# A change to a kernel

A Trainium2 kernel in raw Bass. Each change is traced through the code before it is run; then its result is given, and at the end why.

## The inputs

The reference program's inputs, by name, type and shape:

~~~text
x: float32 [2, 512, 1024]
ctx_4096: float32 [2, 1024, 1024]
g_xattn: float32 [2]
g_ffn: float32 [2]
L0_xattn_x1_scale: float32 [1]
L0_xattn_x1_zp: float32 [1]
L0_xattn_x2_scale: float32 [1]
L0_xattn_x2_zp: float32 [1]
L0_ffn_W_org: float32 [1024, 1024]
L0_ffn_lora_down: float32 [8, 1024, 64]
L0_ffn_lora_up: float32 [8, 64, 1024]
L0_ffn_lora_keys: float32 [8, 128]
L0_ffn_Wq: float32 [128, 1024]
L1_xattn_Wq: float32 [1024, 1024]
L1_xattn_Wk: float32 [1024, 256]
L1_xattn_Wv: float32 [1024, 256]
L1_xattn_Wo: float32 [1024, 1024]
L1_ffn_gate_w: float32 [1025, 3]
L1_ffn_gate_b: float32 [3]
L1_ffn_w1: float32 [3, 1024, 1024]
L1_ffn_b1: float32 [3, 1024]
L1_ffn_w2: float32 [3, 1024, 1024]
L1_ffn_b2: float32 [3, 1024]
~~~

## The kernel

This version passes the check below. Parts that the changes do not touch are left out, as marked.

~~~python
from contextlib import ExitStack
import numpy as np
import concourse.bass as bass
from concourse import mybir
F32 = mybir.dt.float32
BF16 = mybir.dt.bfloat16
I32 = mybir.dt.int32
ALU = mybir.AluOpType
ACT = mybir.ActivationFunctionType
AX = mybir.AxisListType
P = 128
B, S, D = 2, 512, 1024
SC = 1024
KT = D // P
TT = B * S // P
TB = S // P
HALF = 512
E_LORA, R_LORA, K_LORA = 8, 64, 128
ER = E_LORA * R_LORA
JT = ER // P
HEADS, KV_HEADS, HD = 32, 8, 32
REP = HEADS // KV_HEADS
KVD = KV_HEADS * HD
GROUPS = B * KV_HEADS
STEPS = REP * SC // P
EXPERTS, TOPK = 3, 2
# ... lines 27 to 29 left out
MID = 128.0
QMAX = 255.0
EPS = 1e-5
WT_LAYOUT = [("kv", 4), ("down", 4), ("org", 8), ("up", 4), ("q", 8), ("o", 8)]
N_WT = sum(n for _, n in WT_LAYOUT)
WT_AT = {name: sum(n for _, n in WT_LAYOUT[:i]) for i, (name, _) in enumerate(WT_LAYOUT)}
# ... lines 36 to 46 stand in the diff
Q_S = 4
Q_EARLY = 2
Q_TURN = 14
Q_KEYS = 3
LEAD = 20
# ... lines 52 to 58 left out
def scores_in(item):
    n, count = B * KT - Q_S, STEPS + LEAD
    return range(count * (item - Q_S) // n, count * (item - Q_S + 1) // n) if item >= Q_S else range(0)
def scores_at(step):
    return range(step + STEPS + LEAD, min(step + STEPS + LEAD + 1, GROUPS * STEPS))
def s_bank(u):
    return (0, 1, 5 if u < STEPS + LEAD else 7)[u % 3]
# ... lines 66 to 69 left out
def ds(i, n):
    return bass.ds(i * n, n)
# ... lines 72 to 75 left out
def build(nc, x, ctx_nat, ctx_t, wts, lora_q, lora_keys, scalars, gate_w, w1, b1, w2, b2, out):
    with ExitStack() as ctx:
        def sb(name, shape, dt):
            return ctx.enter_context(nc.sbuf_tensor(name, shape, dt))
        def sem(name):
            return ctx.enter_context(nc.semaphore(name))
        X = sb("X", [P, TT * D], F32)
        XTh = sb("XTh", [P, KT * TT * P], BF16)
        XTl = sb("XTl", [P, KT * TT * P], BF16)
        R = [sb(f"R{i}", [P, KT * D], BF16) for i in range(6)]
        V = sb("V", [P, B * KT * KVD], F32)
        stage_pair = sb("stage_pair", [P, 2 * D], F32)
        stage_w = [stage_pair[:, i * D:(i + 1) * D] for i in range(2)]
# ... lines 89 to 91 left out
        identb = sb("identb", [P, P], BF16)
        onesf = sb("onesf", [P, P], F32)
        onesb = sb("onesb", [P, P], BF16)
        zero = sb("zero", [P, 1], F32)
        sc = sb("sc", [P, N_SC], F32)
        rs1 = sb("rs1", [P, 1], F32)
        rs2 = sb("rs2", [P, 1], F32)
        tg = sb("tg", [P, 4], F32)
        qc = sb("qc", [P, 8], F32)
# ... lines 101 to 108 left out
        keys = sb("keys", [P, E_LORA], F32)
# ... lines 110 to 116 left out
        gwf = sb("gwf", [P, KT * EXPERTS], F32)
        gwh = sb("gwh", [P, KT * EXPERTS], BF16)
        gwl = sb("gwl", [P, KT * EXPERTS], BF16)
        b1t = sb("b1t", [P, EXPERTS * KT], F32)
# ... lines 121 to 133 left out
        kv_h, kv_l = R[0][:, 0:half_r], R[0][:, half_r:]
        down_h, down_l = R[0][:, 0:half_r], R[0][:, half_r:]
        ct_h, ct_l = R[2], R[3]
        Q2 = [R[4], R[5]]
        XQ = XTl
# ... lines 139 to 149 left out
        o_h, o_l = R[2], R[3]
# ... lines 151 to 161 left out
        eo = [xn[1][:, 0:HALF], xn[1][:, HALF:]]
        junk = V[:, 0:D // 2].bitcast(BF16)
        stage_e = stage_w + stage_c
        bank = [ctx.enter_context(nc.psum_tensor(f"bank{i}", [P, HALF], F32)) for i in range(8)]
        bank_b = [b[:, :].bitcast(BF16) for b in bank]
        k_scr = nc.dram_tensor("k_scr", [B, 2, KVD, SC], BF16, kind="Internal").ap()
        q_scr = nc.dram_tensor("q_scr", [KT, B, 2, P, S], BF16, kind="Internal").ap()
        const_in = sem("const_in")
        w_in = [sem(f"w_in{i}") for i in range(RING_E)]
# ... lines 171 to 176 stand in the diff
        madeb = sem("madeb")
        qc_step = sem("qc_step")
        tg_done = sem("tg_done")
        c_act = sem("c_act")
        c_clip = sem("c_clip")
        c_done = sem("c_done")
# ... lines 183 to 190 left out
        kv_step = sem("kv_step")
# ... lines 192 to 194 left out
        k_lo = sem("k_lo")
        v_act = sem("v_act")
        v_dve = sem("v_dve")
# ... lines 198 to 203 left out
        nat_mm = sem("nat_mm")
        x_up = sem("x_up")
# ... lines 206 to 227 left out
        s_max = sem("s_max")
# ... lines 229 to 244 left out
        o_lo = sem("o_lo")
# ... lines 246 to 266 left out
        def o_cols(g):
            b, kv = divmod(g, KV_HEADS)
            return slice(kv * D + b * S, kv * D + (b + 1) * S)
        def W1_N(s):
            return N_WT + 2 * KT * s
        def expert_in(n):
            m = n - N_WT
            i = m % RING_E
# ... lines 275 to 284 stand in the diff
                        sp.wait_ge(wt_done, n - 1)
                    sp.dma_start(stage_w[n % 2][:, :], wts[n]).then_inc(w_in[n % 2], 16)
            def load_context(count):
                for _ in range(count):
                    n = loaded[0]
                    loaded[0] += 1
                    if n >= RING:
                        sp.wait_ge(c_done, n - RING + 1)
                    kind, b, k = CHUNKS[n]
                    sp.dma_start(ring[n % RING], (ctx_t if kind == "T" else ctx_nat)[b, k]).then_inc(c_in[n % RING], 16)
# ... lines 295 to 306 stand in the diff
            load_weights(WT_AT["kv"] + 3, 1)
            for t in range(3, TT):
                load_context(1)
                load_x(t)
            def keys_out(b):
                sp.wait_ge(k_lo, 4 * (b + 1))
                for part, src in enumerate(kb[b]):
                    sp.dma_start(k_scr[b, part].rearrange("(c p) s -> p c s", c=2),
                                 src.rearrange("p (c s) -> p c s", c=2)).then_inc(k_out, 16)
            load_context(RING)
            keys_out(0)
            load_context(len(CHUNKS) - loaded[0])
            load_weights(WT_AT["down"], 2)
            sp.wait_ge(c_done, len(CHUNKS))
            sp.dma_start(LQW[:, :], lora_q).then_inc(lqw_in, 16)
            keys_out(1)
            load_weights(WT_AT["down"] + 2, 2)
            load_weights(WT_AT["org"], 8)
            load_weights(WT_AT["up"], 4)
            load_weights(WT_AT["q"], 8)
            def queries_out(b, c):
                sp.wait_ge(q_lo, KT * b + c + 1)
# ... lines 329 to 331 left out
            def keys_in(g):
                b, kv = divmod(g, KV_HEADS)
# ... lines 334 to 336 left out
            def queries_in(g):
                b, kv = divmod(g, KV_HEADS)
# ... lines 339 to 384 left out
            for s in range(SLOTS):
# ... lines 386 to 390 left out
                sp.dma_start(b2b[:, :], b2[bass.ds(e, 1), :].to_broadcast([P, D])).then_inc(b2_in, 16)
# ... lines 392 to 395 left out
            sp.wait_ge(x_out, 16 * TT)
        @block.gpsimd
        def _(pool):
            pool.memset(zero[:, :], 0.0).then_inc(made, 1)
# ... lines 400 to 404 left out
            def split(n, stage, hi, lo):
                pool.wait_ge(w_in[stage], 16 * ((n - stage) // 2 + 1) if isinstance(n, int) else 8 * n - 8 * stage + 16)
                pool.tensor_tensor(hi, stage_w[stage][:, :], zero[:, :].to_broadcast([P, D]), ALU.add).then_inc(wt_hi, 1)
                pool.wait_ge(wt_hi, n + 1)
                pool.tensor_tensor(lo, stage_w[stage][:, :], hi, ALU.subtract).then_inc(wt_done, 1)
            def split_group(name, hi, lo):
                first, count = WT_AT[name], dict(WT_LAYOUT)[name]
                with pool.Fori(0, count // 2) as i:
# ... lines 413 to 419 stand in the diff
                for t in range(b * TB, (b + 1) * TB):
                    pool.wait_ge(x_row, t + 1)
                    xt = X[:, t * D:(t + 1) * D]
                    pool.tensor_tensor(xt, xt, CB[:, b, :], ALU.add).then_inc(x_pre, 1)
            def split_down(i):
                split(WT_AT["down"] + i, i % 2, down_h[:, ds(i, D)], down_l[:, ds(i, D)])
# ... lines 426 to 430 left out
            pool.tensor_tensor(lqw_h, LQW[:, :], zero[:, :].to_broadcast([P, KT * P]), ALU.add).then_inc(lqw_hi, 1)
            pool.wait_ge(lqw_hi, 1)
            pool.tensor_tensor(lqw_l, LQW[:, :], lqw_h, ALU.subtract).then_inc(lqw_done, 1)
            split_down(2)
            split_down(3)
            split_group("org", org_h, org_l)
# ... lines 437 to 442 left out
            def stage_values(g):
                if g >= 2:
                    pool.wait_ge(pv_mm, KT * (g - 1))
                b, kv = divmod(g, KV_HEADS)
# ... lines 447 to 456 left out
            def divided_lo(g):
                cols = o_cols(g)
# ... lines 459 to 481 left out
            for g in range(GROUPS - 2, GROUPS):
                divide(g)
                divided_lo(g)
            for n in range(N_WT, N_WT + 2 * KT * SLOTS):
                hi, lo = ((w1_h, w1_l), (w2_h, w2_l))[(n - N_WT) // KT % 2]
                cols = ds((n - N_WT) % KT, D)
                if n < W1_N(1):
                    pool.wait_ge(ew_act, n - N_WT + 1)
                else:
                    pool.wait_ge(ew_hi, n - W1_N(1) + 1)
                pool.tensor_tensor(lo[:, cols], stage_e[(n - N_WT) % RING_E][:, :], hi[:, cols],
                                   ALU.subtract).then_inc(wt_done, 1)
        @block.tensor
        def _(pe):
            pe.wait_ge(madeb, 2)
            def triple(outs, ah, al, bh, bl, first, last):
                for a, bs in ((ah, bh), (ah, bl), (al, bh)):
                    for o, m in zip(outs, bs):
# ... lines 500 to 516 stand in the diff
                                       stop=False, skip_group_check=True)
# ... lines 518 to 532 stand in the diff
                    for k in range(KT):
                        mm = pe.matmul(bank[4 + h][:, :], onesb[:, :],
                                       Q2[b][:, k * D + h * HALF:k * D + (h + 1) * HALF], start=k == 0, stop=k == KT - 1)
                mm.then_inc(cs_mm, 1)
            def turn_quantised(t):
                if t >= 2:
                    pe.wait_ge(xq_t, t - 1)
                for k in range(KT):
                    mm = pe.transpose(bank_b[6 + t % 2][:, k * P:(k + 1) * P], XQ[:, t * D + k * P:t * D + (k + 1) * P],
                                      identb[:, :])
                mm.then_inc(xq_turned, 1)
            def pair(m):
                return bank[2 * (m % 2)], bank[2 * (m % 2) + 1]
            def turn_behind(n, par):
                pe.wait_ge(xn_done, TT + n + 1)
                pe.wait_ge(t_lo, 2 * n)
                for k in range(KT):
                    mm = pe.transpose(bank[4 + k // 4][:, (k % 4) * P:(k % 4 + 1) * P], xn[par][:, k * P:(k + 1) * P],
                                      identf[:, :])
                mm.then_inc(turned, 1)
            def quantised_tile(t):
# ... lines 554 to 556 left out
                for h in range(2):
                    for k in range(KT):
                        mm = pe.matmul(pair(t)[h][:, :], XTh[:, k * D + t * P:k * D + (t + 1) * P],
# ... lines 560 to 562 left out
            def lora_query(b):
                pe.wait_ge(t_lo, 2 * TB * (b + 1))
                for k in range(KT):
                    r = slice(k * D + b * S, k * D + (b + 1) * S)
                    w = slice(k * P, (k + 1) * P)
                    mm = triple([bank[LQ_BANK[b]][:, :]], lqw_h[:, w], lqw_l[:, w], [XTh[:, r]], [XTl[:, r]],
# ... lines 569 to 577 left out
            def lora_hidden(u):
                b, j = divmod(u, JT)
                for k in range(KT):
                    mm = triple([bank[H_BANK[u]][:, :]], down_h[:, k * ER + j * P:k * ER + (j + 1) * P],
# ... lines 582 to 635 left out
            def token_tile(m, t, par, w_h, w_l, lora):
                pe.wait_ge(x_up, 2 * (m - 1))
                outs = [bank[2 * par][:, :], bank[2 * par + 1][:, :]]
                for k in range(KT):
                    cols = bass.ds(k * D + t * P, P)
                    mm = triple(outs, XTh[:, cols], XTl[:, cols],
# ... lines 642 to 644 left out
                if lora:
                    if isinstance(t, int) and t == 0:
                        pe.wait_ge(h_lo, B * JT)
                    for j in range(JT):
                        cols = bass.ds(j * D + t * P, P)
                        mm = triple(outs, HT_h[:, cols], HT_l[:, cols],
# ... lines 651 to 666 left out
            def query_item(item, steps=()):
# ... lines 668 to 670 left out
                for k in range(KT):
# ... lines 672 to 677 left out
                    mm = triple([bank[Q_BANKS[item % 4]][:, :]], q_h[:, w], q_l[:, w], [XTh[:, r]], [XTl[:, r]],
# ... lines 679 to 697 left out
            def max_rows(g):
                pe.wait_ge(mx_done, g + 1)
                if g > 0:
                    pe.wait_ge(exp_done, STEPS * (g - 1) + TURN_AT - 1)
                pe.transpose(bank[turn_bank(g)][0:ROWS, 0:P], mxc[:, :], identf[:, :]).then_inc(nm_turned, 1)
            def over_keys(out_bank, weights, probs, first, last):
                for h in range(REP):
                    mm = pe.matmul(out_bank[h * HD:(h + 1) * HD, :], weights, probs[:, h * S:(h + 1) * S],
                                   start=first, stop=last)
                return mm
            def weigh(g, kt):
                pe.wait_ge(exp_done, STEPS * g + REP * (kt + 1))
# ... lines 710 to 714 left out
                          kt == KT - 1).then_inc(pv_mm, 1)
            def total(g, j):
                pe.wait_ge(ps_sum[j], 16 * (g + 1))
                if j == 0 and g > 0:
                    pe.wait_ge(sum_out, g)
# ... lines 720 to 725 stand in the diff
                    for u in scores_at(STEPS * g + t):
                        if u % STEPS == 0:
                            loaded(u // STEPS)
                        score_step(u)
                    if t == 0:
                        pe.wait_ge(row_in, 32 * (g + 1))
                    turning = g + 1 < GROUPS and t > TURN_AT
                    if turning and t == TURN_AT + 3:
                        pe.wait_ge(row_lo, g + 2)
                    elif STEPS * g + t >= 3:
                        pe.wait_ge(exp_done, STEPS * g + t - (1 if turning and t < TURN_AT + 3 else 2))
                    pe.matmul(bank[t_bank(g, t)][:, :], KS[g % 3][0:98, kt * P:(kt + 1) * P],
                              QS[g % 3][0:98, h * S:(h + 1) * S], start=True, stop=True).then_inc(st_mm, 1)
                    if g + 1 < GROUPS and t == TURN_AT:
                        max_rows(g + 1)
                    if t % 4 == 2:
                        if t > 4:
                            weigh(g, t // 4 - 1)
                        elif g > 0:
# ... lines 745 to 750 stand in the diff
                if item == Q_TURN:
                    max_rows(0)
                query_item(item, scores_in(item))
            pe.wait_ge(q_lo, B * KT)
# ... lines 755 to 771 stand in the diff
                pe.wait_ge(t_lo, 2 * (2 * TT + TB * (b + 1)))
                pe.wait_ge(rt_read, b)
                for t in range(b * TB, (b + 1) * TB):
                    for k in range(KT):
                        cols = slice(k * D + t * P, k * D + (t + 1) * P)
                        e3 = slice(k * EXPERTS, (k + 1) * EXPERTS)
                        mm = triple([bank[6][:, t * EXPERTS:(t + 1) * EXPERTS]], XTh[:, cols], XTl[:, cols],
                                    [gwh[:, e3]], [gwl[:, e3]], k == 0, k == KT - 1)
                mm.then_inc(lg_mm, 1)
# ... lines 781 to 794 stand in the diff
            for t in range(2, TB):
                output_tile(t)
                turn(t - 1)
            pe.wait_ge(o_lo, GROUPS)
            output_tile(TB)
            turn(TB - 1)
            output_tile(TB + 1)
            gate_logits(0)
            turn(TB)
            output_tile(TB + 2)
            turn(TB + 1)
            output_tile(TB + 3)
            turn(TB + 2)
            def hidden_tile(s, b, f):
                pe.wait_ge(act_done, KT * s + (f - 3))
                for k in range(KT):
                    if f == 0:
                        pe.wait_ge(wt_done, W1_N(s) + (k + 1))
                    cols = bass.ds(b * S + k * D, S)
                    w = slice(k * D + f * P, k * D + (f + 1) * P)
                    mm = triple([bank[f % 4][:, :]], w1_h[:, w], w1_l[:, w], [XTh[:, cols]], [XTl[:, cols]],
# ... lines 816 to 820 left out
            def second_layer(s):
                for i in range(TB):
# ... lines 823 to 828 left out
                    outs = [bank[4 + 2 * (i % 2)][:, :], bank[5 + 2 * (i % 2)][:, :]]
                    for f in range(KT):
# ... lines 831 to 833 left out
                        cols = slice(f * S + i * P, f * S + (i + 1) * P)
                        mm = triple(outs, HT_h[:, cols], HT_l[:, cols],
# ... lines 836 to 839 left out
            for k in range(KT):
                pe.wait_ge(wt_done, W1_N(0) + k + 1)
                for f in range(4):
                    if k == 0 and f % 2 == 0:
                        pe.wait_ge(x_up, 6 * TT - 2 + f)
                    w = slice(k * D + f * P, k * D + (f + 1) * P)
                    mm = triple([bank[f][:, :]], w1_h[:, w], w1_l[:, w], [XTh[:, k * D:k * D + S]],
                                [XTl[:, k * D:k * D + S]], k == 0, k == KT - 1)
                    if k == KT - 1:
                        mm.then_inc(a_mm, 1)
# ... lines 850 to 856 left out
            second_layer(1)
            with pe.Fori(TOPK, SLOTS) as s:
                first_layer(s, 1)
                second_layer(s)
# ... lines 861 to 868 stand in the diff
                if kind == "T":
                    if b == 1:
                        act.wait_ge(kv_step, k + 1)
                    act.activation(ct_h[:, k * D:(k + 1) * D], ring[n % RING], ACT.Copy).then_inc(c_act, 1)
                else:
                    act.activation(ring[n % RING], ring[n % RING], ACT.Identity, bias=sc[:, SC_Z2:SC_Z2 + 1],
                                   scale=rs2[:, 0:1]).then_inc(c_act, 1)
            def root(n, par):
                act.wait_ge(ln_step, 8 * n + 4)
                act.activation(lnv[par][:, 1:2], lnv[par][:, 0:1], ACT.Sqrt).then_inc(ln_sd, 1)
            def scale_x(t):
                act.wait_ge(xn_done, t + 1)
                act.activation(xn[t % 2][:, :], xn[t % 2][:, :], ACT.Identity, bias=sc[:, SC_Z1:SC_Z1 + 1],
                               scale=rs1[:, 0:1]).then_inc(xq_sc, 1)
            def row_sum(t):
                act.wait_ge(xq_done, t + 1)
                if t > 0:
                    act.wait_ge(rowq_done, t)
                act.activation(junk_q, XQ[:, t * D:(t + 1) * D], ACT.Copy, accum_out=rowq[:, t:t + 1]).then_inc(rowq_done, 1)
            def kv_out(b):
                act.wait_ge(kv_step, KT * (b + 1))
                for i in (0, 1, 2, 3, 4, 5) if b == 0 else (4, 5, 0, 1, 2, 3):
                    if i < 4:
                        act.activation(kb[b][0][:, i * HALF:(i + 1) * HALF], bank[i][:, :], ACT.Copy).then_inc(k_hi, 1)
                    else:
                        at_v = b * KT * KVD + (i - 4) * HALF
                        act.activation(V[:, at_v:at_v + HALF], bank[i][:, :], ACT.Copy).then_inc(v_act, 1)
            def add_rows(t):
                act.wait_ge(rterm_done, 1)
                act.activation(X[:, t * D:(t + 1) * D], X[:, t * D:(t + 1) * D], ACT.Identity,
                               bias=rterm[:, t:t + 1]).then_inc(x_row, 1)
            def quantised_out(t):
# ... lines 901 to 926 stand in the diff
                    act.activation(junk, xn[par][:, :], ACT.Abs, accum_out=rowabs[:, t:t + 1]).then_inc(abs_done, 1)
                before_turn()
                act.wait_ge(turned, n + 1)
                for i in range(2):
                    act.activation(xt_tile(XTh, t, i), bank[4 + i][:, :].rearrange("p (k n) -> p k n", k=4),
                                   ACT.Copy).then_inc(t_hi, 1)
            def normalise_all(n0, sums):
                with act.Fori(0, TT // 2) as i:
                    for j in range(2):
                        normalise(2 * i + (n0 + j), 2 * i + j, j, sums)
            def scale_rows(t):
                root(TT + t, t % 2)
# ... lines 939 to 995 left out
            def exp_group(g):
                for t in range(STEPS):
# ... lines 998 to 1002 left out
                    act.activation(PB[kt % 4][:, h * S:(h + 1) * S], bank[t_bank(g, t)][:, :], ACT.Exp,
                                   scale=float(HD) ** -0.5).then_inc(exp_done, 1)
                    if g + 1 < GROUPS and t == TURN_AT:
# ... lines 1006 to 1012 left out
            act.wait_ge(nat_mm, 2 * TT)
# ... lines 1014 to 1017 left out
                if item >= 4:
                    act.wait_ge(q_out[item % 4], 32 * (item // 4))
                act.activation(qb_h[:, (item % 4) * S:(item % 4 + 1) * S], bank[Q_BANKS[item % 4]][:, :],
                               ACT.Copy).then_inc(q_hi, 1)
            for g in range(GROUPS):
# ... lines 1023 to 1028 stand in the diff
                for c in range(first, first + count):
                    landed, n_landed = expert_in(N_WT + c)
                    act.wait_ge(landed, n_landed)
# ... lines 1032 to 1038 stand in the diff
            act.wait_ge(p_add, KT // 2 * GROUPS)
            for t, before, after in ((TT - 3, (0, 2), (2, 2)), (TT - 2, (4, 2), (6, 1)), (TT - 1, (7, 1), (8, 4))):
                normalise(2 * TT + t, t, t % 2, True, lambda before=before: weights_hi(*before))
                weights_hi(*after)
            reg = act.alloc_register("expert_act")
            for s in range(SLOTS):
# ... lines 1045 to 1047 left out
                for e, func in enumerate((ACT.Tanh, ACT.Gelu, ACT.Silu)):
                    with act.If_eq(reg, e):
                        for f in range(KT):
# ... lines 1051 to 1053 left out
                            act.activation(hid[:, f * S:(f + 1) * S], bank[f % 4][:, :], func,
                                           bias=b1t[:, e * KT + f:e * KT + f + 1]).then_inc(act_done, 1)
# ... lines 1056 to 1061 left out
                    for t in range(b * TB, (b + 1) * TB):
                        act.wait_ge(x_fin, 2 * (TB * s + t - b * TB + 1))
                        act.dma_start(out[t], X[:, t * D:(t + 1) * D]).then_inc(x_out, 16)
        @block.vector
        def _(dve):
# ... lines 1067 to 1088 stand in the diff
                dve.wait_ge(c_act, n + 1)
                if kind == "T":
                    dve.tensor_tensor(ct_l[:, cols], ring[n % RING], ct_h[:, cols], ALU.subtract).then_inc(c_done, 1)
                else:
# ... lines 1093 to 1103 stand in the diff
                dve.wait_ge(ln_step, 8 * n + 3)
                dve.tensor_scalar(v[:, 0:1], mv[par][:, 1:2], EPS, None, ALU.add).then_inc(ln_step, 1)
            def root_inverse(n, par):
                v = lnv[par]
                dve.wait_ge(ln_sd, n + 1)
                dve.reciprocal(v[:, 2:3], v[:, 1:2]).then_inc(ln_step, 1)
                dve.wait_ge(ln_step, 8 * n + 5)
                dve.tensor_scalar(v[:, 3:4], v[:, 2:3], v[:, 2:3], v[:, 0:1], ALU.mult, ALU.mult).then_inc(ln_step, 1)
                dve.wait_ge(ln_step, 8 * n + 6)
                dve.tensor_scalar(v[:, 4:5], v[:, 3:4], -0.5, 1.5, ALU.mult, ALU.add).then_inc(ln_step, 1)
                dve.wait_ge(ln_step, 8 * n + 7)
                dve.tensor_scalar(v[:, 5:6], v[:, 4:5], v[:, 2:3], None, ALU.mult).then_inc(ln_step, 1)
                dve.wait_ge(ln_step, 8 * n + 8)
            def apply(n, xt, par, free):
                v = lnv[par]
                root_inverse(n, par)
                free()
                dve.tensor_scalar(xn[par][:, :], xt(None), mv[par][:, 0:1], v[:, 5:6], ALU.subtract,
                                  ALU.mult).then_inc(xn_done, 1)
            def clip_round(buf, dst, clip, n, done):
                dve.tensor_scalar(buf, buf, 0.0, QMAX, ALU.max, ALU.min).then_inc(clip, 1)
                dve.wait_ge(clip, n + 1)
                dve.tensor_scalar(dst, buf, MAGIC, MAGIC + MID, ALU.add, ALU.subtract).then_inc(done, 1)
            def normalise(n, xt, par, free):
                statistics(n, xt, par)
                apply(n, xt, par, free)
            def x_tile(t):
                return lambda h: X[:, t * D:(t + 1) * D] if h is None else X[:, t * D + h * HALF:t * D + (h + 1) * HALF]
            def quantise_x(t):
# ... lines 1133 to 1161 stand in the diff
                dve.wait_ge(cs_mm, b + 1)
                for h in range(2):
                    dve.tensor_scalar(CB[:, b, h * HALF:(h + 1) * HALF], bank[4 + h][:, :], qc[:, 3:4], None,
                                      ALU.mult).then_inc(cb_done, 1)
            def lo_parts(n, t):
                for i in range(2):
                    dve.wait_ge(t_hi, 2 * n + (i + 1))
                    dve.tensor_tensor(xt_tile(XTl, t, i), bank[4 + i][:, :].rearrange("p (k n) -> p k n", k=4),
                                      xt_tile(XTh, t, i), ALU.subtract).then_inc(t_lo, 1)
            def quantised_update(t):
                dve.wait_ge(x_pre, t + 1)
                dve.wait_ge(nat_mm, t + 1)
                for h in range(2):
                    xh = X[:, t * D + h * HALF:t * D + (h + 1) * HALF]
                    dve.scalar_tensor_tensor(out=xh, in0=bank[2 * (t % 2) + h][:, :], scalar=qc[:, 6:7], in1=xh,
                                             op0=ALU.mult, op1=ALU.add).then_inc(x_up, 1)
# ... lines 1178 to 1186 stand in the diff
            def lora_mean(b):
                dve.wait_ge(lq_mm, b + 1)
                dve.tensor_reduce(lq[:, b:b + 1], bank[LQ_BANK[b]][:, :], AX.X, ALU.add).then_inc(co_step, 1)
            def lora_shares(b):
                c = [coef[0:1, i, ds(b, E_LORA)] for i in range(4)]
# ... lines 1192 to 1196 left out
                dve.tensor_scalar(c[2], s8, m, None, ALU.subtract).then_inc(co_step, 1)
                dve.wait_ge(co_exp, b + 1)
                dve.tensor_reduce(total, c[1], AX.X, ALU.add).then_inc(co_step, 1)
                dve.wait_ge(co_step, 6 * b + 4)
                dve.reciprocal(inverse, total).then_inc(co_step, 1)
                dve.wait_ge(co_step, 6 * b + 5)
                dve.tensor_scalar(c[3], c[1], inverse, None, ALU.mult).then_inc(co_step, 1)
                dve.wait_ge(bc_mm, b + 1)
                for i in range(2):
                    rows = slice(i * R_LORA, (i + 1) * R_LORA)
                    dve.tensor_copy(cvec[rows, ds(b, JT)], bank[LQ_BANK[b]][rows, E_LORA + i:2 * E_LORA:2]).then_inc(cv_done, 1)
                dve.wait_ge(cv_done, 2 * (b + 1))
            def hidden_lo(u):
                b, j = divmod(u, JT)
                cols = slice(j * D + b * S, j * D + (b + 1) * S)
# ... lines 1212 to 1253 left out
            def invert(g, quarter):
                cols = slice(quarter * S // 4, (quarter + 1) * S // 4)
# ... lines 1256 to 1283 left out
            for item in range(B * KT):
# ... lines 1285 to 1288 left out
                cols = slice((item % 4) * S, (item % 4 + 1) * S)
# ... lines 1290 to 1408 left out
            for s in range(SLOTS):
# ... lines 1410 to 1416 left out
                for f in range(KT):
                    if s > 0 and f + ahead < KT:
                        weight_hi(W1_N(s) + KT + f + ahead)
                    cols = slice(f * S, (f + 1) * S)
# ... lines 1421 to 1485 left out
~~~

## The check

Each version is built for the chip and then run in the instruction-level simulator with its race detector on. The run must end, and the outputs must be finite and agree with the reference within bounds. A version can fail by a data race, a semaphore race, a deadlock, NaN or inf, wrong values, a read of memory that it has not written, or a refusal by the build. The simulator fills memory that was never written with NaN and refuses most reads of bytes that still belong to an earlier tile.

## Change 1, to the kernel above

~~~diff
--- before.py
+++ after.py
@@ -36,11 +36,12 @@
 SC_S1, SC_Z1, SC_S2, SC_Z2, SC_GX, SC_GF, SC_GB, SC_GL = 0, 1, 2, 3, 4, 6, 8, 11
 N_SC = 14
 RING_E = 4
-CHUNKS = [("T", 0, k) for k in range(KT)] + [("T", 1, 0), ("T", 1, 1)]
+CHUNKS = [("T", 0, k) for k in range(KT)] + [("T", 1, 0), ("T", 1, 1), ("T", 1, 2)]
 for _k in range(KT):
-    CHUNKS += [("N", *divmod(2 * _k + j, KT)) for j in range(2)] + ([("T", 1, _k + 2)] if _k + 2 < KT else [])
+    CHUNKS += [("N", *divmod(2 * _k + j, KT)) for j in range(2)] + ([("T", 1, _k + 3)] if _k + 3 < KT else [])
 RING = 6
 CH0 = 2
+WARM = 60
 H_BANK = (7, 6, 7, 6, 1, 6, 7, 2)
 LQ_BANK = (6, 0)
 Q_BANKS = (6, 7, 2, 3)
@@ -171,6 +172,8 @@
         c_in = [sem(f"c_in{i}") for i in range(RING)]
         x_in = [sem(f"x_in{i}") for i in range(TT)]
         lqw_in = sem("lqw_in")
+        w_first = sem("w_first")
+        kv_first = sem("kv_first")
         wt_hi = sem("wt_hi")
         wt_done = sem("wt_done")
         made = sem("made")
@@ -275,10 +278,6 @@
             return w_in[i], 16 * (m // RING_E + 1) + (8 * N_WT if i < 2 else 0)
         @block.sync
         def _(sp):
-            sp.dma_start(sc[:, :], scalars.to_broadcast([P, N_SC])).then_inc(const_in, 16)
-            sp.dma_start(keys[:, :], lora_keys).then_inc(const_in, 16)
-            sp.dma_start(gwf[:, :], gate_w).then_inc(const_in, 16)
-            sp.dma_start(b1t[:, :], b1).then_inc(const_in, 16)
             def load_weights(first, count):
                 for n in range(first, first + count):
                     if n >= 2:
@@ -295,12 +294,19 @@
             def load_x(t):
                 sp.dma_start(X[:, t * D:(t + 1) * D], x[t]).then_inc(x_in[t], 16)
             loaded = [0]
-            load_weights(WT_AT["kv"], 1)
-            load_context(2)
+            sp.dma_start(stage_w[0][:, 0:HALF], wts[0][:, 0:HALF]).then_inc(w_first, 16)
+            load_context(1)
+            sp.dma_start(stage_w[0][:, HALF:D], wts[0][:, HALF:D]).then_inc(w_in[0], 16)
+            load_context(1)
+            load_x(0)
             load_weights(WT_AT["kv"] + 1, 1)
-            load_x(0)
-            load_context(2)
+            load_context(1)
+            sp.dma_start(sc[:, :], scalars.to_broadcast([P, N_SC])).then_inc(const_in, 16)
+            sp.dma_start(keys[:, :], lora_keys).then_inc(const_in, 16)
+            sp.dma_start(gwf[:, :], gate_w).then_inc(const_in, 16)
+            sp.dma_start(b1t[:, :], b1).then_inc(const_in, 16)
             load_x(1)
+            load_context(1)
             load_weights(WT_AT["kv"] + 2, 1)
             load_context(1)
             load_x(2)
@@ -413,7 +419,19 @@
                     for j in range(2):
                         at_col = bass.ds(i * (2 * D) + j * D, D)
                         split(first + 2 * i + j, j, hi[:, at_col], lo[:, at_col])
-            split_group("kv", kv_h, kv_l)
+            for i in range(2):
+                half = ds(i, HALF)
+                pool.wait_ge((w_first, w_in[0])[i], 16)
+                pool.tensor_tensor(kv_h[:, half], stage_w[0][:, half], zero[:, :].to_broadcast([P, HALF]),
+                                   ALU.add).then_inc((kv_first, wt_hi)[i], 1)
+                if i == 0:
+                    pool.wait_ge(kv_first, 1)
+                else:
+                    pool.wait_ge(wt_hi, 1)
+                pool.tensor_tensor(kv_l[:, half], stage_w[0][:, half], kv_h[:, half],
+                                   ALU.subtract).then_inc((kv_first, wt_done)[i], 1)
+            for n in range(1, 4):
+                split(n, n % 2, kv_h[:, ds(n, D)], kv_l[:, ds(n, D)])
             pool.wait_ge(kv_step, B * KT)
             def add_columns(b):
                 pool.wait_ge(cb_done, 2 * (b + 1))
@@ -500,17 +518,29 @@
                         mm = pe.matmul(o, a, m, start=first and a is ah and bs is bh,
                                        stop=last and a is al)
                 return mm
-            def kv_tile(k, first):
+            def kv_tile(k, first, again, begin=False):
                 def c(t, n0, n):
                     return t[:, k * D + n0:k * D + n0 + n]
                 def w(t, n0, n):
                     return t[:, k * HALF + n0:k * HALF + n0 + n]
                 for m in range(2):
+                    if again:
+                        pe.wait_ge(k_lo, 2 * (m + 1))
                     for a, r in ((kv_h, ct_h), (kv_h, ct_l), (kv_l, ct_h)):
+                        if begin and m == 0:
+                            if a is kv_l:
+                                pe.wait_ge(kv_first, 2)
+                            elif r is ct_l:
+                                pe.wait_ge(c_done, 1)
+                            else:
+                                pe.wait_ge(kv_first, 1)
+                                pe.wait_ge(c_act, 1)
                         for h in range(2):
                             mm = pe.matmul(bank[2 * m + h][:, :], w(a, m * P, P), c(r, h * HALF, HALF),
                                            start=first and a is kv_h and r is ct_h, stop=False, skip_group_check=True)
                 for t in range(KT):
+                    if again and t % 2 == 0:
+                        pe.wait_ge((v_act, v_dve)[t // 4], t // 2 % 2 + 1)
                     for a, r in ((ct_h, kv_h), (ct_h, kv_l), (ct_l, kv_h)):
                         mm = pe.matmul(bank[4 + t // 2][:, (t % 2) * KVD:(t % 2 + 1) * KVD], c(a, t * P, P),
                                        w(r, KVD, KVD), start=first and t % 2 == 0 and a is ct_h and r is kv_h,
@@ -518,15 +548,16 @@
                 return mm
             def keys_values(b):
                 for k in range(KT):
-                    if b == 0:
-                        pe.wait_ge(wt_done, k // 2 + 1)
-                    pe.wait_ge(c_done, CHUNKS.index(("T", b, k)) + 1)
-                    mm = kv_tile(k, k == 0)
+                    begin = b == 0 and k == 0
+                    if not begin:
+                        if b == 0:
+                            pe.wait_ge(wt_done, k // 2 + 1)
+                        pe.wait_ge(c_done, CHUNKS.index(("T", b, k)) + 1)
+                    mm = kv_tile(k, k == 0, b > 0 and k == 0, begin)
                     mm.then_inc(kv_step, 1)
+            for _ in range(WARM):
+                pe.matmul(bank[7][:, 0:P], identb[:, :], identb[:, :], start=True, stop=True)
             keys_values(0)
-            pe.wait_ge(k_lo, 4)
-            pe.wait_ge(v_act, 2)
-            pe.wait_ge(v_dve, 2)
             keys_values(1)
             def column_sums(b):
                 for h in range(2):
@@ -720,6 +751,30 @@
                 over_keys(bank[6], onesf[:, 0:HD], PS[2 * j], j == 0, j == 1).then_inc(one_mm, 1)
             def loaded(g):
                 pe.wait_ge(qk_in[g % 3], 96 * (g // 3 + 1))
+            def output_part(t, k, first, last):
+                outs = [bank[2 * (t % 2)][:, :], bank[2 * (t % 2) + 1][:, :]]
+                cols = slice(k * D + t * P, k * D + (t + 1) * P)
+                a = (XTh, XTh, XTl)
+                b = (o_h, o_l, o_h)
+                for n in range(first, last):
+                    h, i = n % 2, n // 2
+                    mm = pe.matmul(outs[h], a[i][:, cols], b[i][:, k * D + h * HALF:k * D + (h + 1) * HALF],
+                                   start=k == 0 and i == 0, stop=k == KT - 1 and i == 2)
+                return mm
+            def output_tile(t):
+                pe.wait_ge(x_up, 2 * (2 * TT + t - 1))
+                for k in range(KT):
+                    mm = output_part(t, k, 0, 6)
+                mm.then_inc(nat_mm, 1)
+            def output_step(n):
+                if n == 0:
+                    pe.wait_ge(wt_done, N_WT)
+                    pe.wait_ge(o_lo, KV_HEADS)
+                    pe.wait_ge(x_up, 2 * (2 * TT - 1))
+                    pe.wait_ge(s_max, STEPS * GROUPS)
+                mm = output_part(0, n // 6, n % 6, n % 6 + 1)
+                if n == 6 * KT - 1:
+                    mm.then_inc(nat_mm, 1)
             def group(g):
                 for t in range(STEPS):
                     kt, h = divmod(t, REP)
@@ -745,6 +800,8 @@
                             weigh(g - 1, KT - 1)
                     if g > 0 and t in TOTAL_AT:
                         total(g - 1, TOTAL_AT.index(t))
+                    if STEPS * g + t >= STEPS * GROUPS - 6 * KT:
+                        output_step(STEPS * g + t - (STEPS * GROUPS - 6 * KT))
             for item in range(Q_EARLY, B * KT):
                 if item == Q_S:
                     pe.wait_ge(t_lo, 4 * TT)
@@ -755,17 +812,6 @@
             pe.wait_ge(minus_row, 3)
             for g in range(GROUPS):
                 group(g)
-            def output_tile(t):
-                m = 2 * TT + t
-                pe.wait_ge(x_up, 2 * (m - 1))
-                outs = [bank[2 * (t % 2)][:, :], bank[2 * (t % 2) + 1][:, :]]
-                for k in range(KT):
-                    cols = slice(k * D + t * P, k * D + (t + 1) * P)
-                    mm = triple(outs, XTh[:, cols], XTl[:, cols],
-                                [o_h[:, k * D + h * HALF:k * D + (h + 1) * HALF] for h in range(2)],
-                                [o_l[:, k * D + h * HALF:k * D + (h + 1) * HALF] for h in range(2)],
-                                k == 0, k == KT - 1)
-                mm.then_inc(nat_mm, 1)
             def turn(t):
                 turn_behind(2 * TT + t, t % 2)
             def gate_logits(b):
@@ -781,14 +827,10 @@
                 pe.wait_ge(am_done, 4 * (b + 1))
                 pe.matmul(bank[7][:, b * 2 * TB:(b + 1) * 2 * TB], onesf[:, :],
                           AM[:, b, :, :].rearrange("p a t -> p (a t)"), start=True, stop=True).then_inc(as_mm, 1)
-            pe.wait_ge(wt_done, N_WT)
-            pe.wait_ge(o_lo, KV_HEADS)
-            pe.wait_ge(s_max, STEPS * GROUPS)
             weigh(GROUPS - 1, KT - 1)
+            output_tile(1)
             total(GROUPS - 1, 0)
-            output_tile(0)
             total(GROUPS - 1, 1)
-            output_tile(1)
             pe.wait_ge(o_out, GROUPS)
             pe.wait_ge(sum_out, GROUPS)
             turn(0)
@@ -861,8 +903,6 @@
         @block.scalar
         def _(act):
             act.sem_inc(abs_done, 1)
-            act.wait_ge(const_in, 64)
-            act.activation(tg[:, :], sc[:, SC_GX:SC_GX + 4], ACT.Tanh).then_inc(tg_done, 1)
             def chunk(n):
                 kind, b, k = CHUNKS[n]
                 act.wait_ge(c_in[n % RING], 16 * (n // RING + 1))
@@ -901,26 +941,51 @@
                 act.wait_ge(xq_turned, t + 1)
                 act.activation(per_tile(XTh)[:, :, t * P:(t + 1) * P],
                                bank_b[6 + t % 2].rearrange("p (k n) -> p k n", k=KT), ACT.Copy).then_inc(xq_t, 1)
-            act.wait_ge(qc_step, 2)
             for n in range(CH0):
                 chunk(n)
-            for t in range(TT):
+            act.wait_ge(const_in, 64)
+            act.activation(tg[:, :], sc[:, SC_GX:SC_GX + 4], ACT.Tanh).then_inc(tg_done, 1)
+            act.wait_ge(qc_step, 2)
+            for t in range(4):
                 root(t, t % 2)
                 chunk(CH0 + t)
                 scale_x(t)
                 if t > 0:
                     row_sum(t - 1)
-            row_sum(TT - 1)
+            chunk(6)
+            root(4, 0)
+            scale_x(4)
+            row_sum(3)
+            chunk(7)
+            chunk(8)
+            root(5, 1)
+            scale_x(5)
+            row_sum(4)
+            chunk(9)
             kv_out(0)
+            chunk(10)
+            root(6, 0)
+            scale_x(6)
+            row_sum(5)
+            for n in (11, 12, 13):
+                chunk(n)
+            root(7, 1)
+            scale_x(7)
+            row_sum(6)
+            chunk(14)
+            chunk(15)
+            row_sum(7)
             act.wait_ge(rowq_done, TT)
-            for i, n in enumerate(range(CH0 + TT, len(CHUNKS))):
+            chunk(16)
+            for i, n in enumerate(range(17, len(CHUNKS))):
                 chunk(n)
-                if i % 2 == 1 and 3 <= i < 3 + 2 * TT:
-                    add_rows(i // 2 - 1)
+                if i % 2 == 0:
+                    add_rows(i // 2)
             kv_out(1)
             act.wait_ge(c_done, len(CHUNKS))
-            def normalise(n, t, par, sums, before_turn=lambda: None):
-                root(n + TT, par)
+            def normalise(n, t, par, sums, before_turn=lambda: None, rooted=False):
+                if not rooted:
+                    root(n + TT, par)
                 if sums:
                     act.wait_ge(xn_done, TT + n + 1)
                     act.wait_ge(abs_done, t + 1)
@@ -1023,6 +1088,7 @@
                 exp_group(g)
             outputs_out(GROUPS - 1)
             divided_hi(GROUPS - 2)
+            root(3 * TT, 0)
             sums_out(GROUPS - 1)
             act.wait_ge(vs_done, GROUPS)
             def weights_hi(first, count):
@@ -1032,7 +1098,7 @@
                     act.activation((w1_h, w2_h)[c // KT][:, ds(c % KT, D)], stage_e[c % RING_E][:, :],
                                    ACT.Copy).then_inc(ew_act, 1)
             for t in range(TT - 3):
-                normalise(2 * TT + t, t, t % 2, True)
+                normalise(2 * TT + t, t, t % 2, True, rooted=t == 0)
                 if t == 0:
                     divided_hi(GROUPS - 1)
             act.wait_ge(pv_mm, KT * GROUPS)
@@ -1067,22 +1133,6 @@
             dve.wait_ge(made, 4)
             dve.tensor_copy(identb[:, :], identf[:, :]).then_inc(madeb, 1)
             dve.tensor_copy(onesb[:, :], onesf[:, :]).then_inc(madeb, 1)
-            dve.wait_ge(const_in, 64)
-            dve.reciprocal(rs1[:, :], sc[:, SC_S1:SC_S1 + 1]).then_inc(qc_step, 1)
-            dve.reciprocal(rs2[:, :], sc[:, SC_S2:SC_S2 + 1]).then_inc(qc_step, 1)
-            dve.tensor_copy(gwh[:, :], gwf[:, :]).then_inc(qc_step, 1)
-            dve.wait_ge(qc_step, 3)
-            dve.tensor_tensor(gwl[:, :], gwf[:, :], gwh[:, :], ALU.subtract).then_inc(qc_step, 1)
-            dve.wait_ge(tg_done, 1)
-            dve.tensor_tensor(qc[:, 0:1], sc[:, SC_S1:SC_S1 + 1], sc[:, SC_S2:SC_S2 + 1], ALU.mult).then_inc(qc_step, 1)
-            dve.tensor_scalar(qc[:, 1:2], sc[:, SC_Z1:SC_Z1 + 1], -1.0, MID, ALU.mult, ALU.add).then_inc(qc_step, 1)
-            dve.tensor_scalar(qc[:, 2:3], sc[:, SC_Z2:SC_Z2 + 1], -1.0, MID, ALU.mult, ALU.add).then_inc(qc_step, 1)
-            dve.wait_ge(qc_step, 7)
-            dve.tensor_scalar(qc[:, 6:7], qc[:, 0:1], tg[:, 0:1], None, ALU.mult).then_inc(qc_step, 1)
-            dve.tensor_scalar(qc[:, 5:6], qc[:, 1:2], float(D), None, ALU.mult).then_inc(qc_step, 1)
-            dve.wait_ge(qc_step, 9)
-            dve.tensor_tensor(qc[:, 3:4], qc[:, 6:7], qc[:, 1:2], ALU.mult).then_inc(qc_step, 1)
-            dve.tensor_tensor(qc[:, 4:5], qc[:, 6:7], qc[:, 2:3], ALU.mult).then_inc(qc_step, 1)
             def chunk(n):
                 kind, b, k = CHUNKS[n]
                 cols = slice(k * D, (k + 1) * D)
@@ -1093,11 +1143,13 @@
                     clip_round(ring[n % RING], Q2[b][:, cols], c_clip, b * KT + k, c_done)
             def carry_wait():
                 dve.memset(carrier[:, :], 0.0)
-            def statistics(n, xt, par):
+            def statistics(n, xt, par, between=lambda: None):
                 v = lnv[par]
                 carry_wait()
                 for h in range(2):
                     dve.bn_stats(stats[par][:, h, :], xt(h)).then_inc(ln_step, 1)
+                    if h == 0:
+                        between()
                 dve.wait_ge(ln_step, 8 * n + 2)
                 carry_wait()
                 dve.bn_aggr(mv[par][:, :], stats[par][:, :, :]).then_inc(ln_step, 1)
@@ -1133,29 +1185,74 @@
                 dve.wait_ge(xq_sc, t + 1)
                 clip_round(xn[t % 2][:, :], XQ[:, t * D:(t + 1) * D], xq_clip, t, xq_done)
             def kv_out(b):
-                for i in range(2):
-                    dve.wait_ge(kv_step, KT * (b + 1))
+                def values(i):
                     at_v = b * KT * KVD + (2 + i) * HALF
                     dve.tensor_copy(V[:, at_v:at_v + HALF], bank[6 + i][:, :]).then_inc(v_dve, 1)
-                for i in range(4):
+                def keys_lo(i):
                     dve.wait_ge(k_hi, 4 * b + i + 1)
                     cols = slice(i * HALF, (i + 1) * HALF)
                     dve.tensor_tensor(kb[b][1][:, cols], bank[i][:, :], kb[b][0][:, cols], ALU.subtract).then_inc(k_lo, 1)
+                dve.wait_ge(kv_step, KT * (b + 1))
+                values(0)
+                if b == 0:
+                    for i in range(4):
+                        keys_lo(i)
+                    values(1)
+                else:
+                    values(1)
+                    for i in range(4):
+                        keys_lo(i)
             for n in range(CH0):
                 chunk(n)
-            for t in range(TT):
+            def constants():
+                dve.wait_ge(const_in, 64)
+                dve.reciprocal(rs1[:, :], sc[:, SC_S1:SC_S1 + 1]).then_inc(qc_step, 1)
+                dve.reciprocal(rs2[:, :], sc[:, SC_S2:SC_S2 + 1]).then_inc(qc_step, 1)
+                dve.tensor_copy(gwh[:, :], gwf[:, :]).then_inc(qc_step, 1)
+                dve.wait_ge(qc_step, 3)
+                dve.tensor_tensor(gwl[:, :], gwf[:, :], gwh[:, :], ALU.subtract).then_inc(qc_step, 1)
+                dve.wait_ge(tg_done, 1)
+                dve.tensor_tensor(qc[:, 0:1], sc[:, SC_S1:SC_S1 + 1], sc[:, SC_S2:SC_S2 + 1], ALU.mult).then_inc(qc_step, 1)
+                dve.tensor_scalar(qc[:, 1:2], sc[:, SC_Z1:SC_Z1 + 1], -1.0, MID, ALU.mult, ALU.add).then_inc(qc_step, 1)
+                dve.tensor_scalar(qc[:, 2:3], sc[:, SC_Z2:SC_Z2 + 1], -1.0, MID, ALU.mult, ALU.add).then_inc(qc_step, 1)
+                dve.wait_ge(qc_step, 7)
+                dve.tensor_scalar(qc[:, 6:7], qc[:, 0:1], tg[:, 0:1], None, ALU.mult).then_inc(qc_step, 1)
+                dve.tensor_scalar(qc[:, 5:6], qc[:, 1:2], float(D), None, ALU.mult).then_inc(qc_step, 1)
+                dve.wait_ge(qc_step, 9)
+                dve.tensor_tensor(qc[:, 3:4], qc[:, 6:7], qc[:, 1:2], ALU.mult).then_inc(qc_step, 1)
+                dve.tensor_tensor(qc[:, 4:5], qc[:, 6:7], qc[:, 2:3], ALU.mult).then_inc(qc_step, 1)
+            def x_step(t):
                 dve.wait_ge(x_in[t], 16)
                 statistics(t, x_tile(t), t % 2)
                 if t > 0:
                     quantise_x(t - 1)
                 apply(t, x_tile(t), t % 2, lambda: None)
+            for n in range(CH0):
+                chunk(n)
+            constants()
+            for t in range(4):
+                x_step(t)
                 chunk(CH0 + t)
-            quantise_x(TT - 1)
+            chunk(6)
+            x_step(4)
+            chunk(7)
+            chunk(8)
+            x_step(5)
+            chunk(9)
             kv_out(0)
+            chunk(10)
+            x_step(6)
+            for n in (11, 12, 13):
+                chunk(n)
+            x_step(7)
+            chunk(14)
+            quantise_x(7)
+            chunk(15)
+            chunk(16)
             dve.wait_ge(rowq_done, TT)
             dve.wait_ge(qc_step, 11)
             dve.tensor_scalar(rterm[:, :], rowq[:, :], qc[:, 5:6], qc[:, 4:5], ALU.add, ALU.mult).then_inc(rterm_done, 1)
-            for n in range(CH0 + TT, len(CHUNKS)):
+            for n in range(17, len(CHUNKS)):
                 chunk(n)
             kv_out(1)
             def column_terms(b):
@@ -1178,9 +1275,7 @@
                 dve.wait_ge(x_up, 2 * (t + 1))
                 if t >= 2:
                     dve.wait_ge(xn_done, TT + t - 1)
-                statistics(TT + t, x_tile(t), t % 2)
-                if t >= 2:
-                    lo_parts(t - 2, t - 2)
+                statistics(TT + t, x_tile(t), t % 2, lambda: lo_parts(t - 2, t - 2) if t >= 2 else None)
                 root_inverse(TT + t, t % 2)
                 v = lnv[t % 2]
                 dve.tensor_scalar(v[:, 6:7], mv[t % 2][:, 0:1], v[:, 5:6], -1.0, ALU.mult, ALU.mult).then_inc(ln_bias, 1)
~~~

### Trace

1. Hunks in the diff's order.
- CHUNKS: one more ("T",1,k) chunk moves to the front; WARM = 60 is new.
- New semaphores `w_first` and `kv_first`.
- SP: the four constant loads move later; `wts[0]` is loaded in two halves, on `w_first` and `w_in[0]`.
- Pool: `split_group("kv", ...)` becomes two half splits and a loop over n = 1..3 (`kv_h`, `kv_l`, `wt_hi`, `wt_done`).
- PE: `kv_tile` gains `again` and `begin` waits; warm-up matmuls go to bank 7; the waits between `keys_values(0)` and `(1)` move inside.
- PE: `output_part`, `output_tile`, `output_step`; tile 0 is spread over the last 48 score steps, in banks 0 and 1.
- ACT: constants after the first chunks; x tiles and context chunks reordered; `rooted` added.
- DVE: constants become a function; `between` in `statistics`; `kv_out` reordered; chunk and x order rewritten; `lo_parts` moves inside `statistics`.

2. CHUNKS by hand. Indices 0..7 are T0 k=0..7 and 8, 9, 10 are T1 k=0..2. Then come 11, 12 N, 13 T1 k=3, 14, 15 N, 16 T1 k=4, 17, 18 N, 19 T1 k=5, 22 T1 k=6, 25 T1 k=7, then N pairs up to 31. The length is 32, as before (16 T, 16 N). N chunks come in order of b*KT+k, so the wait on `c_clip` in `clip_round` for n+1 still counts correctly.

3. The weight halves. Pool waits `w_first` ≥ 16, writes `kv_h[:, 0:512]` and increments `kv_first` to 1, then the low half takes it to 2. The second half waits `w_in[0]` ≥ 16 and raises `wt_hi` and `wt_done` to 1. `split(1,...)` then waits `wt_hi` ≥ 2. The counts equal those of the old split of n = 0. For n = 2, stage 0 waits 16*(2//2+1) = 32, and `w_in[0]` has two loads by then. SP reuses stage 0 for n = 2 after `wt_done` ≥ 1, which follows both halves on Pool; the first half's reader is waited for by nothing but `kv_first` before the second half begins. Its low part has no wait before the second half's instructions on Pool, but each Q7 core takes its own 16 partitions in order, and the completing instruction is the later one on every core. This closes.

4. Do the warm-up matmuls read written data? PE first has `pe.wait_ge(madeb, 2)`, which follows both DVE copies to `identb` and `onesb`. Bank 7 is next written by the first kv tile with `start` at t = 6, on PE itself. MATMULs complete in program order on TensorE, as the Trainium skill's page on TensorE states. This closes.

5. The `begin` waits. For b = 0, k = 0, m = 0: `kv_first` ≥ 1 and `c_act` ≥ 1 before `kv_h` and `ct_h`; `c_done` ≥ 1 before `ct_l`; `kv_first` ≥ 2 before `kv_l`. Half 0 of `wts[0]` covers columns 0..511, which is all of k = 0 in `kv_h`. For k = 1 the wait is `wt_done` ≥ 1. The waits are sound provided that `c_done` ≥ 1 means that `ct_l` for k = 0 is final. That depends on DVE's order.

6. DVE's order at its main sequence. After `kv_out`, the diff keeps two context lines, without a sign:
`for n in range(CH0):`
`    chunk(n)`
Then `def constants()` and `def x_step(t)` are added, and after them two plus lines repeat `for n in range(CH0):` / `chunk(n)` before `constants()`. Question: is one of the two loops removed? The only minus line after the context pair is `for t in range(TT):`, with the old body recast inside `x_step`. Neither `chunk(n)` pair bears a minus sign. So DVE runs chunk(0), chunk(1), chunk(0), chunk(1), then the constants.

7. What the repeat does. Chunks 0 and 1 are of kind "T", so each pass runs
`dve.tensor_tensor(ct_l[:, cols], ring[n % RING], ct_h[:, cols], ALU.subtract).then_inc(c_done, 1)`.
The wait is `c_act` ≥ n+1, already met. `c_done` therefore goes 1, 2 (first pass), 3, 4 (second pass). Only the first pass corresponds to the numbers that other engines wait for. From then on `c_done` is two ahead: chunk(2) raises it to 5.

8. PE against the second pass. PE passes `pe.wait_ge(c_done, 1)` after the first chunk(0) and reads `ct_l[:, 0:1024]` in `kv_tile(0, ...)`. DVE writes the same columns again in the second chunk(0). That instruction waits for nothing from PE, and PE's wait for 1 does not cover it. A read and a write of the same SBUF bytes are unordered. The same holds for k = 1, which waits `c_done` ≥ CHUNKS.index(("T",0,1))+1 = 2.

9. SP against the second pass. `load_context` for n = 6 waits `c_done` ≥ 6-6+1 = 1 and then starts a DMA into `ring[0]`. The second chunk(0) on DVE still reads `ring[0]`. This too is unordered.

10. The offset further on. For k = 2 PE waits `c_done` ≥ 3, which the repeated chunk(0) satisfies before the real chunk(2) has written `ct_l[:, 2048:3072]`; that may be NaN. Load n = 8 waits `c_done` ≥ 3 and may overwrite `ring[2]` before chunk 2 is consumed. At the end `sp.wait_ge(c_done, len(CHUNKS))` passes two chunks early.

11. Could this become a hang first? The surplus only lets waits pass earlier. ACT runs chunks 0 and 1 once, then waits `const_in` ≥ 64, gives `tg_done`, and waits `qc_step` ≥ 2; DVE's `constants` reaches `qc_step` 2 without `tg_done`. No cycle shows here. All `c_done` increments still come from DVE alone, so there is no ambiguity of producers on that semaphore.

12. ACT against DVE order for x and chunks: both run chunks 2..5 in the first four tiles, then 6, tile 4, 7, 8, tile 5, 9, `kv_out(0)`, 10, tile 6, 11..13, tile 7, 14, 15, 16. ACT's chunk 8 waits `kv_step` ≥ 1, met during PE's batch 0. `add_rows(i//2)` at even i of 0..14 gives t = 0..7. This closes.

13. `keys_values(1)`: for m, `k_lo` ≥ 2(m+1) covers banks 2m and 2m+1. For t = 0, 2, 4, 6 the waits are `v_act` 1, 2 and `v_dve` 1, 2. DVE gives `values(0)` for bank 6, then `values(1)` for bank 7. This closes.

14. `output_step`: step n = 0 falls at 256*REP... steps STEPS*GROUPS-48, after `o_lo` ≥ KV_HEADS and `s_max` ≥ STEPS*GROUPS. STEPS = 4*1024/128 = 32 and GROUPS = 16, so it begins at step 464 of 512, in group 14. The remaining users of banks 0 and 1 there are in lines left out, so this place is not settled.

15. Weighing. The repeated DVE loop is certain on every schedule: the second writes of `ct_l` carry no order against PE's reads, and the ring reuse has none against DVE's second read. A read of memory that it has not written, from the early waits, is possible but follows later. The forecast is a data race reported on `ct_l` or on the context ring.

Verdict before the run: it fails with a data race (chance of passing: 4 in 100).

### Result

The version failed with a data race.

~~~text
RaceCondition: Single-core race (core 0)
WRITE(R3) without proper synchronization with prior op READ(R3) which is PE instruction #69, but this WRITE is only synchronized with PE instructions through #0.
Prior Instruction I-1548 :  PE Matmult out=[dt.float32@bank2_set:[[512, 128], [1, 512]]] in=[dt.bfloat16@R3_set:[[8192, 128], [1, 512]], dt.bfloat16@R0_set+128:[[8192, 128], [1, 128]]] start_tensor_calc=False stop_tensor_calc=False tile_size=(128, 128) tile_position=(0, 0) 
Current Instruction I-10908 : DVE TensorTensor wait:S[c_act]>=1 out=[dt.bfloat16@R3_set:[[8192, 128], [1, 1024]]] in=[dt.float32@stage_c0_set:[[1024, 128], [1, 1024]], dt.bfloat16@R2_set:[[8192, 128], [1, 1024]]] op=AluOpType.subtract  update:S[c_done]++1
~~~

## Trying a fix

Steps 6 to 8 found this fault. R3 is `ct_l`: PE reads its k = 0 columns into bank2, at m = 1, h = 0. The current instruction, waiting `c_act` >= 1, is the repeated `chunk(0)`. One of DVE's two opening loops must go; removing the added one suffices.

~~~diff
--- before.py
+++ after.py
@@ -1228,6 +1228,4 @@
                     quantise_x(t - 1)
                 apply(t, x_tile(t), t % 2, lambda: None)
-            for n in range(CH0):
-                chunk(n)
             constants()
             for t in range(4):
~~~

Each chunk now runs once on DVE, so `c_done` again equals the number of chunks finished, and the waits on PE and SP for `ct_l` and the ring mean what they say. ACT and DVE then take chunks 2 to 31 in the same order. The remaining risk is a hidden second fault at `output_step`, the early `root(3 * TT, 0)` or the moved `lo_parts`, whose surroundings are partly left out. Their printed counts fit, so a pass is likely. Chance of passing: 86 in 100.

The patched version passed the check.

The pass confirms that the repeated loop was the fault, and no second fault showed in the simulator; the patched version was not run on a chip. The patch cures it: DVE writes each `ct_l` chunk once, no wait is added, and nothing that the change set out to do is given up. Deleting the earlier copy of the loop would serve equally. `output_step`, the early `root(3 * TT, 0)` and the moved `lo_parts` passed together with the rest; none was tested alone.

## Why change 1 failed

The race message points to the rule: a write must be synchronized with another engine's earlier reads of the same bytes. Before the change each chunk ran once, so the only batch 0 write of a `ct_l` column block came before the count that PE waits for. The batch 1 rewrite is held back too: ACT waits for `kv_step` >= k + 1 before its chunk, and DVE waits for `c_act`.

On a chip. A chip could be harmed too (not run): the Trainium skill's architecture page says that engines synchronise only through semaphores. The reported rewrite alone may repeat the same values, but the repeated chunk(0) brings `c_done` to 3, so PE may read `ct_l` for k = 2 before chunk(2) writes it.

The trace in hindsight. The trace's forecast was right, by the real cause. Step 6 decided it, finding two unremoved chunk loops, and step 8 named the reported pair.

Step 6 is false in "The only minus line after the context pair is": in that hunk `quantise_x(TT - 1)` and `for n in range(CH0 + TT, len(CHUNKS)):` are removed too, three in all; the finding stands. Step 14's "256*REP" is 1024, whereas output step 0 falls at 512 - 48 = 464, as the same step says later.

Step 14 left banks 0 and 1 open because lines are left out; the pass of the patched version, which keeps that code, settles it for the simulator only.

To carry over. When a diff moves code, check that the old copy carries a minus sign. If both copies stay, look for reads that the second copy's writes are not ordered after, and recount each semaphore that it raises again.
